# A change to a kernel

A Trainium2 kernel in Tile. Each change is traced through the code before it is run; then its result is given, and at the end why.

## The inputs

From the reference program:

~~~python
kernel_name = 'mk_decoder_preln_d2_seqx_r4_3a4373'
~~~

The reference program's inputs, by name, type and shape:

~~~text
x: float32 [16, 112, 256]
ctx_1024: float32 [16, 375, 256]
L0_attn_Wq: float32 [256, 256]
L0_attn_bq: float32 [256]
L0_attn_Wk: float32 [256, 256]
L0_attn_bk: float32 [256]
L0_attn_Wv: float32 [256, 256]
L0_attn_bv: float32 [256]
L0_attn_Wo: float32 [256, 256]
L0_attn_bo: float32 [256]
L0_xattn_W_Q: float32 [256, 256]
L0_xattn_b_Q: float32 [256]
L0_xattn_W_K: float32 [256, 256]
L0_xattn_b_K: float32 [256]
L0_xattn_W_V: float32 [256, 256]
L0_xattn_b_V: float32 [256]
L0_xattn_W_O: float32 [256, 256]
L0_xattn_b_O: float32 [256]
L0_ffn_gate_w: float32 [256, 16]
L0_ffn_gate_b: float32 [16]
L0_ffn_shared_wg: float32 [256, 128]
L0_ffn_shared_wu: float32 [256, 128]
L0_ffn_shared_wd: float32 [128, 256]
L0_ffn_experts_wg: float32 [16, 256, 128]
L0_ffn_experts_wu: float32 [16, 256, 128]
L0_ffn_experts_wd: float32 [16, 128, 256]
L1_attn_W_qkv: float32 [256, 3072]
L1_attn_W_out: float32 [1024, 256]
L1_xattn_g1: float32 [256]
L1_xattn_b1: float32 [256]
L1_xattn_g2: float32 [256]
L1_xattn_b2: float32 [256]
L1_xattn_Wq: float32 [256, 512]
L1_xattn_Wkv: float32 [256, 1024]
L1_xattn_Wout: float32 [512, 256]
L1_xattn_bout: float32 [256]
L1_ffn_router_w: float32 [256, 8]
L1_ffn_router_b: float32 [8]
L1_ffn_w_c_fc: float32 [8, 256, 1024]
L1_ffn_b_c_fc: float32 [8, 1, 1024]
L1_ffn_w_gate: float32 [8, 256, 1024]
L1_ffn_b_gate: float32 [8, 1, 1024]
L1_ffn_w_c_proj: float32 [8, 1024, 256]
L1_ffn_b_c_proj: float32 [8, 1, 256]
~~~

## The kernel

This version passes the check below. Parts that the changes do not touch are left out, as marked.

~~~python
from contextlib import ExitStack
import numpy as np
import concourse.bass as bass
import concourse.tile as tile
from concourse import mybir
from concourse._compat import with_exitstack
F32 = mybir.dt.float32
U32 = mybir.dt.uint32
AF = mybir.ActivationFunctionType
ALU = mybir.AluOpType
AX = mybir.AxisListType
PSUM = bass.MemoryType.PSUM
DRAM = bass.MemoryType.DRAM
B, L, D = 16, 112, 256
# ... lines 15 to 22 left out
E1, CAP, HF = 8, 33, 1024
HB = B // 2
P0 = 12
PB = CAP - P0
NA, NL = P0 * B, PB * B
RANKS = 4
# ... lines 29 to 31 left out
def _constants():
# ... lines 33 to 48 left out
    parts = {
# ... lines 50 to 56 left out
        "before": p[:, None] < np.arange(L)[None, :],
        "ones": np.ones((128, 128)),
        "rev16": rows(E0 - np.arange(E0)),
        "rev8": rows(E1 - np.arange(E1)),
        "io8": rows(np.arange(E1)),
# ... lines 62 to 76 left out
    at, out, o = {}, [], 0
    for name, a in parts.items():
        at[name] = (o, a.shape[1])
        out.append(np.asarray(a, np.float32))
# ... lines 81 to 84 left out
def tile_decoder(ctx: ExitStack, tc: tile.TileContext, t: dict, out: bass.AP):
# ... lines 86 to 88 left out
    cp = pool(ctx, "const", 1)
# ... lines 90 to 95 left out
        return banks.tile([128, 512], F32, tag="B", name="pT")
    mm = nc.tensor.matmul
    def mm_sum(o, terms):
        for i, (l, r) in enumerate(terms):
            mm(o, l, r, start=(i == 0), stop=(i == len(terms) - 1))
    def bcast(ap, n):
        return ap.unsqueeze(len(ap.shape)).to_broadcast(list(ap.shape) + [n])
    def over(ap, n):
        return ap.unsqueeze(1).to_broadcast([ap.shape[0], n, ap.shape[1]])
# ... lines 105 to 107 left out
    early = CONST_AT["before"][0]
# ... lines 109 to 114 left out
    def const(name, p=128):
        o, n = CONST_AT[name]
        return call[:p, o : o + n]
    ident = const("ident")
    ones = const("ones")
# ... lines 120 to 123 left out
    WR = 6144
    w_all = wp.tile([128, 3 * WR], F32, tag="w", name="w_all")
    def load_w(at, parts):
        views, o = [], at
        for w in parts:
# ... lines 129 to 131 left out
            views.append(v)
# ... lines 133 to 184 left out
    def normed(dst, src, mv, r):
        return nc.vector.tensor_scalar(dst, src, mv, r, ALU.subtract, ALU.mult)
    normed_last = []
# ... lines 188 to 190 left out
    def norm_one(lp, b, keep=None, affine=None, dst=None):
        if keep is None:
            mv = sm.tile([L, 2], F32, tag="nmv", name="nmv", bufs=4)
            r = sm.tile([L, 1], F32, tag="nr", name="nr", bufs=4)
        else:
            mv, r = keep[0][:, b, :], keep[1][:, b : b + 1]
        xn = lp.tile([L, D], F32, tag="xn", name="xn", bufs=2) if dst is None else dst
        stats_of(mv, x[:, b, :])
        rstd_pow(r, mv[:, 1:2])
        normed_last[:] = [normed(xn, x[:, b, :], mv[:, 0:1], r)]
        if affine is not None:
            mv2 = sm.tile([L, 2], F32, tag="nmv", name="nmv", bufs=4)
            r2 = sm.tile([L, 1], F32, tag="nr", name="nr", bufs=4)
            stats_of(mv2, xn)
            rstd_pow(r2, mv2[:, 1:2])
            normed(xn, xn, mv2[:, 0:1], r2)
        def to_xnT():
            pt = bank()
            for c in range(2):
                nc.tensor.transpose(pt[:, c * L : (c + 1) * L], xn[:, c * 128 : (c + 1) * 128], ident[:L, :L])
            if affine is None:
                nc.vector.tensor_copy(
                    xnT[:, :, b * L : (b + 1) * L], pt[:, : 2 * L].rearrange("p (c l) -> p c l", l=L)
                )
            else:
                for c in range(2):
                    nc.scalar.activation(
                        xnT[:, c, b * L : (b + 1) * L],
                        pt[:, c * L : (c + 1) * L],
                        AF.Identity,
                        bias=vec(affine[1] + c),
                        scale=vec(affine[0] + c),
                    )
        return to_xnT
    def xT(c, b, n=1):
# ... lines 226 to 233 stand in the diff
            m, at, oh = b1(f"m{k}"), b1(f"at{k}"), bn(f"oh{k}")
            eq = bn("eq")
            nc.vector.tensor_reduce(m, cur, AX.X, ALU.max)
            nc.vector.tensor_tensor(eq, cur, bcast(m, n), ALU.is_equal)
            nc.vector.tensor_tensor(eq, eq, over(rev, nb), ALU.mult)
            nc.vector.tensor_reduce(at, eq, AX.X, ALU.max)
            nc.vector.tensor_tensor(oh, eq, bcast(at, n), ALU.is_equal)
            got.append((oh, m))
            if k == 0:
                cur = bn("rest")
                nc.vector.scalar_tensor_tensor(
                    cur.rearrange("p b n -> p (b n)"),
                    oh.rearrange("p b n -> p (b n)"),
                    -BIG,
                    v.rearrange("p b n -> p (b n)"),
                    ALU.mult,
                    ALU.add,
                )
        return got
    ew = w_all[:, : E0 * 768]
    def load_expert(e):
        for i, n in enumerate(("wg", "wu")):
            v = ew[:, e * 768 : e * 768 + 512].rearrange("p (c n) -> p c n", c=2)
            nc.sync.dma_start(v[:, :, i * 128 : (i + 1) * 128], rows_of(t[f"L0_ffn_experts_{n}"][e]))
        nc.sync.dma_start(ew[:, e * 768 + 512 : (e + 1) * 768], t["L0_ffn_experts_wd"][e])
    w_sh = w_all[:, 2 * WR + 4096 : 2 * WR + 4864]
    for i, n in enumerate(("wg", "wu")):
        nc.sync.dma_start(
            w_sh[:, i * 256 : (i + 1) * 256].rearrange("p (c n) -> p c n", c=2), rows_of(t[f"L0_ffn_shared_{n}"])
        )
    nc.sync.dma_start(w_sh[:, 512:], t["L0_ffn_shared_wd"])
    RW = D + 2
    f0s = ExitStack()
    f0 = pool(f0s, "f0keep", 1)
# ... lines 268 to 273 left out
    def empty_rows():
        nc.gpsimd.memset(fill, 0.0)
        nc.gpsimd.tensor_copy(fill[:, D : D + 1], const("none_id"))
# ... lines 277 to 279 left out
    def swiglu(sp, pg, pu, n):
        sg = sp.tile([128, n], F32, tag=f"sg{n}", name="sg", bufs=3)
        nc.scalar.activation(sg, pg, AF.Silu)
        nc.vector.tensor_tensor(sg, sg, pu, ALU.mult)
        return sg
    AHEAD = (0, 4, 8, 12)
# ... lines 286 to 314 left out
    def k_ahead(i, m):
# ... lines 316 to 318 left out
        mm_sum(pk[:, :S], [(wkv_a[0][:, c, m * 128 : (m + 1) * 128], acTs[i][:, c, :]) for c in range(2)])
        nc.scalar.copy(akv[i][:, m, :], pk[:, :S])
        if m == 3:
            nc.scalar.dma_start(kd[AHEAD[i]], akv[i])
    def v_ahead(i, j):
# ... lines 324 to 330 left out
        mm_sum(pv[:KC, :], [(acTs[i][:, c, j * KC : (j + 1) * KC], wkv_a[0][:, c, 512:]) for c in range(2)])
        nc.scalar.copy(akv[i][:, j, :], pv[:KC, :])
# ... lines 333 to 345 left out
    def take(n):
        for _ in range(n):
            ahead.pop(0)()
# ... lines 349 to 352 left out
    one16 = const("one16")
    kz, qz, va, mx = [], [], [], []
    def x0_buffers(p):
        i = len(kz)
        one = lambda shape, name: p.tile(shape, F32, tag=f"{name}{i}", name=f"{name}{i}")
        kz.append(one([128, NQ, S], "kz"))
        qz.append(one([128, NQ, L], "qz"))
        va.append(one([KC, NKC, 16, 32], "va"))
        mx.append(one([L, NQ, 4, 32], "mx"))
# ... lines 362 to 367 left out
    def spread(dst, src):
# ... lines 369 to 373 left out
        return i_.ins
    cTs, kz_loaded = {}, {}
    def prep_c(b):
        cT = e0.tile([128, 2, S], F32, tag="cT", name="cT", bufs=1)
        for c in range(2):
# ... lines 379 to 383 left out
            nc.scalar.copy(cT[:, c, :], pt[:, :S])
        cTs[b] = cT
    def prep_q(b):
# ... lines 387 to 389 left out
        for hf in range(2):
            mm_sum(
# ... lines 392 to 394 left out
        for hf in range(2):
            nc.vector.tensor_scalar(
                qn[:, hf, :], pq[:, hf * L : (hf + 1) * L], vec(hf), 0.25, ALU.add, ALU.mult
            )
        spread(qz[b % 2], qn)
    def prep_k(b):
        cT = cTs[b]
        kn = e0.tile([128, 2, S], F32, tag="kn", name="kn", bufs=1)
        for hf in range(2):
            pk = bank()
            mm_sum(pk[:, :S], [(xwk[:, c, hf * 128 : (hf + 1) * 128], cT[:, c, :]) for c in range(2)])
            nc.scalar.activation(kn[:, hf, :], pk[:, :S], AF.Identity, bias=vec(2 + hf), scale=1.0)
        kz_loaded[b] = spread(kz[b % 2], kn)
    def prep_v(b):
        cT = cTs.pop(b)
        for j in range(NKC):
            pv = bank()
            mm_sum(pv[:KC, :D], [(cT[:, c, j * KC : (j + 1) * KC], xwv[:, c, :]) for c in range(2)])
# ... lines 413 to 419 left out
    with ExitStack() as ph:
        lp = pool(ph, "a0", 2)
# ... lines 422 to 428 left out
        tok, block = const("tok", L), const("block")
        heads = lambda a: a.rearrange("p (f h) -> p f h", f=2)
        qks, vas, v2s, qss, qfs, kvs, outs, mvs, xns = ({} for _ in range(9))
        kv2 = [l1.tile([128, 2, 2, 144], F32, tag=f"kv{i}", name=f"kv{i}") for i in range(2)]
        for kv in kv2:
            nc.vector.tensor_copy(
                kv[:, :, :, 136:].rearrange("p f s h -> p (f s) h"), over(block[:, 128:], 4)
# ... lines 436 to 443 left out
        def norm0(b):
            mv, r = mvs.pop(b)
            xns[b] = lp.tile([L, D], F32, tag="xn", name="xn", bufs=3)
            normed(xns[b], x[:, b, :], mv[:, 0:1], r)
            nc.gpsimd.tensor_add(x[:, b, :], x[:, b, :], bo2[:, 0, :])
        def norm0_T(b):
            xn = xns.pop(b)
            pt = bank()
            for c in range(2):
                nc.tensor.transpose(pt[:, c * L : (c + 1) * L], xn[:, c * 128 : (c + 1) * 128], ident[:L, :L])
            nc.scalar.copy(xnT[:, :, b * L : (b + 1) * L], pt[:, : 2 * L].rearrange("p (c l) -> p c l", l=L))
        def project0(b):
            pqk, pv = bank(), bank()
            for i, w in enumerate((wq, wk)):
                mm_sum(pqk[:L, i * D : (i + 1) * D], [(xT(c, b), w[:, c, :]) for c in range(2)])
            mm_sum(pv[:L, :D], [(xT(c, b), wv[:, c, :]) for c in range(2)])
# ... lines 460 to 466 left out
            nc.gpsimd.tensor_tensor(qk, qk, bcast(top, 16), ALU.subtract)
            nc.scalar.activation(qkf, qkf, AF.Exp)
            qks[b], vas[b] = qk, va
        def by_place(b):
# ... lines 471 to 479 left out
            nc.vector.tensor_tensor(rs, bcast(tok, 16), over(tot, 2), ALU.mult)
            v2 = lp.tile([L, 2, 2, 136], F32, tag="v2", name="v2")
            nc.scalar.copy(v2[:, :, :, 128:], rs.rearrange("p s (f h) -> p f s h", f=2))
            for s, e in enumerate((nc.vector, nc.gpsimd)):
                e.tensor_tensor(
# ... lines 485 to 487 left out
                    ALU.mult,
                )
            qss[b], v2s[b] = qs, v2
        def features(b):
            qs, v2, qk = qss.pop(b), v2s.pop(b), qks.pop(b)
# ... lines 493 to 499 left out
            nc.scalar.copy(qf.rearrange("p n l -> p (n l)"), pq[:, : 4 * L])
            kv = kv2[b % 2]
            for f in range(2):
# ... lines 503 to 510 left out
                nc.vector.tensor_tensor(
                    kv[:, f, :, :136], pk[:, :272].rearrange("p (s n) -> p s n", s=2), over(block, 2), ALU.mult
                )
            qfs[b] = qf
        def branches(b):
            qf, kv, va = qfs.pop(b), kv2[b % 2], vas.pop(b)
            po, pc = bank(), bank()
            for f in range(2):
                mm_sum(po[:L, f * 144 : (f + 1) * 144], [(qf[:, 2 * f + s, :], kv[:, f, s, :]) for s in range(2)])
            mm(pc[:L, :D], const("comp", L), va, start=True, stop=True)
            o3 = po[:L, :288].rearrange("p (f n) -> p f n", n=144)
            sums = const("sums", L)
# ... lines 523 to 525 left out
            zt = o3[:, :, 128:136]
            nc.vector.tensor_scalar(sq, o3[:, :, 136:], sums[:, 1:2], None, ALU.mult)
            nc.vector.scalar_tensor_tensor(zs[0], sq, EPS_Z, zt, ALU.mult, ALU.max)
            nc.vector.scalar_tensor_tensor(zs[1], sq, sums[:, 0:1], zt, ALU.mult, ALU.add)
# ... lines 530 to 534 left out
            nc.vector.tensor_tensor(
                a[:, 0, :].rearrange("p (f h m) -> p f h m", f=2, m=16),
                o3[:, :, :128].rearrange("p f (h m) -> p f h m", m=16),
                bcast(heads(sh[:, 0, :]), 16),
                ALU.mult,
            )
            nc.vector.tensor_tensor(
                a[:, 1, :].rearrange("p (h m) -> p h m", m=16),
                pc[:L, :D].rearrange("p (h m) -> p h m", m=16),
                bcast(sh[:, 1, :], 16),
                ALU.mult,
# ... lines 546 to 548 left out
        def out_T0(b):
            a = outs.pop(b)
# ... lines 551 to 553 left out
            nc.scalar.copy(attnT[:, :, :, b], pt[:, : 2 * L].rearrange("p (c l) -> p c l", l=L))
# ... lines 555 to 595 left out
    with ExitStack() as ph:
        lp = pool(ph, "x0", 2)
# ... lines 598 to 610 left out
        mvs, xns = {}, {}
# ... lines 612 to 617 left out
        def norm(b, dst=None):
            mv, r = mvs.pop(b)
            xn = lp.tile([L, D], F32, tag="xn", name="xn", bufs=2) if dst is None else dst
            normed(xn, x[:, b, :], mv[:, 0:1], r)
            xns[b] = xn
        def norm_T(b):
            xn = xns.pop(b)
            pt = bank()
            for c in range(2):
                nc.tensor.transpose(pt[:, c * L : (c + 1) * L], xn[:, c * 128 : (c + 1) * 128], ident[:L, :L])
# ... lines 628 to 631 left out
        def scores(b, g):
            ps = [bank() for _ in range(4)]
            for i in range(4):
                r = slice(32 * i, 32 * i + 32)
# ... lines 636 to 646 left out
        def weights(b, g, qm):
            pw = [bank() for _ in range(4)]
            for j in range(NKC):
                for i in range(4):
                    r = slice(32 * i, 32 * i + 32)
# ... lines 652 to 663 left out
        def values(b, g, pr):
# ... lines 665 to 676 left out
            nc.scalar.copy(oqs[b][:, g, :], po[:, :L])
        def divide(b):
            oq = oqs.pop(b)
# ... lines 680 to 686 left out
            nc.vector.tensor_tensor(
                o.rearrange("p (h d) -> p h d", d=16), p3[:, :, :16], bcast(rd, 16), ALU.mult
            )
            os_[b] = o
        def out_T(b):
            o = os_.pop(b)
# ... lines 693 to 696 left out
            nc.scalar.copy(oT, pt[:, : 2 * L].rearrange("p (c l) -> p c l", l=L))
            return oT
        def out_proj(b, oT):
            po = bank()
            mm_sum(po[:L, :D], [(oT[:, c, :], xwo[:, c, :]) for c in range(2)])
            nc.vector.tensor_add(x[:, b, :], x[:, b, :], po[:L, :D])
        def logits(b):
            pl = bank()
            mm_sum(pl[:L, :E0], [(xT(c, b), gate_w[:, c, :]) for c in range(2)])
            nc.vector.tensor_tensor(lg[:, b, :], pl[:L, :E0], gate_b, ALU.add)
        def out0(b):
# ... lines 708 to 713 left out
            mm_sum(po[:L, :D], terms)
            nc.vector.tensor_add(x[:, b, :], x[:, b, :], po[:L, :D])
        E = mybir.EngineType
        with tc.manual_schedule(engines={E.PE, E.DVE, E.Pool, E.SP}):
# ... lines 718 to 738 left out
            for n, (b, g) in enumerate(quads):
# ... lines 740 to 754 left out
                if b:
# ... lines 756 to 761 left out
                    if g == 3:
                        out_proj(b - 1, oT.pop(b - 1))
# ... lines 764 to 802 left out
    with ExitStack() as ph:
        lp = pool(ph, "f0", 2)
        l1 = pool(ph, "f0one", 1)
        one = lambda shape, name: l1.tile(shape, F32, tag=name, name=name)
        def shared_up(g):
            pg, pu = bank(), bank()
            for i, p in enumerate((pg, pu)):
                mm_sum(
# ... lines 811 to 827 left out
        kap.append(pool(ph, "ahead", 2))
        with tc.manual_schedule(engines={mybir.EngineType.PE, mybir.EngineType.DVE}):
# ... lines 830 to 833 left out
            (oh0, v0), (oh1, v1) = top_two(l1, lg, E0, const("rev16", L))
# ... lines 835 to 838 left out
            pc = bank()
            for i in range(2):
                mm(pc[:, i * L : (i + 1) * L], both[:, i * 128 : (i + 1) * 128], ones[:L, :L], start=True, stop=True)
# ... lines 842 to 845 left out
            nc.vector.tensor_copy(cnt.rearrange("p i l -> p (i l)"), pc[:, : 2 * L])
            take(1)
            pr = bank()
            later = const("later").rearrange("p (i n) -> p i n", i=2)
            mm_sum(
                pr[:L, : B * E0],
                [(const("before", L), both)] + [(cnt[:, i, :], later[:, i, :]) for i in range(2)],
            )
            pn = bank()
            mm_sum(pn[:L, :E0], [(cnt[:, i, :], const("same")) for i in range(2)])
# ... lines 856 to 859 left out
            nc.vector.tensor_copy(meta[:, :, :, 0], const("row_id", L).rearrange("p (k b) -> p k b", k=2))
# ... lines 861 to 866 left out
            nc.vector.tensor_tensor(
                nt, over(const("full", L), E0), bcast(pn[:L, :E0], NT // BLK), ALU.is_lt
            )
            nb, sb, end = one([L, E0], "nb"), one([L, E0], "sb"), one([L, E0], "end")
            nc.vector.tensor_reduce(nb, nt, AX.X, ALU.add)
            lo = one([L, E0, E0], "lo")
            nc.vector.tensor_tensor(
                lo, const("lower", L).rearrange("p (e f) -> p e f", f=E0), over(nb, E0), ALU.mult
# ... lines 875 to 877 left out
            nc.vector.scalar_tensor_tensor(
                pos, over(sb, B), float(BLK), pr[:L, : B * E0].rearrange("p (b n) -> p b n", n=E0), ALU.mult, ALU.add
            )
            slots = []
            for k, o in enumerate((oh0, oh1)):
                at, su = one([L, B], f"at{k}"), l1.tile([L, B], U32, tag=f"su{k}", name=f"su{k}")
                nc.vector.tensor_tensor(o, o, pos, ALU.mult)
                nc.vector.tensor_reduce(at, o, AX.X, ALU.add)
                nc.vector.tensor_copy(su, at)
                slots.append(su)
            nc.vector.tensor_add(end, sb, nb)
            eb = l1.tile([1, NB0, E0], F32, tag="eb", name="eb")
            nc.vector.tensor_tensor(
                eb, over(end[:1], NB0), bcast(const("io_blk", 1), E0), ALU.is_le
# ... lines 892 to 894 left out
            nc.vector.tensor_scalar(ebs, ebs, float(E0 - 1), 768.0, ALU.min, ALU.mult)
# ... lines 896 to 899 left out
            def scatter(group, dst, at, src):
# ... lines 901 to 905 left out
                ).ins
                tc.declare_no_dep(i, group=group, reason="rows of their own")
                tc.add_to_no_dep_group(group, i)
                names[group].append(i.name)
            def after_all(group, i):
                for n in names[group]:
                    tc.add_manual_dep(
                        i.ins, n, mybir.DependencyInfo(mybir.DependencyClass.Sync, mybir.DependencyReason.DATA), reason="rows"
# ... lines 914 to 926 left out
        with tc.manual_schedule(engines={mybir.EngineType.PE, mybir.EngineType.DVE}):
            xbs, xTs, cols, acts, aTs = {}, {}, {}, {}, {}
            def fetch(j):
                if j < stop:
# ... lines 931 to 934 left out
                    if j in (12, 17, 22):
                        with tc.issue_after(got.ins):
                            w_qkv.extend(load_w(2 * WR + 2048 * i, [t["L1_attn_W_qkv"][i]]))
# ... lines 938 to 943 left out
            def up(j):
                cols[j] = nc.tensor.value_load(ebi[0:1, j : j + 1], min_val=0, max_val=(E0 - 1) * 768)
                xt = xTs.pop(j)
                pu = bank()
                mm_sum(
# ... lines 949 to 952 left out
            def turn_act(j):
                pt = bank()
                nc.tensor.transpose(pt[:, :BLK], acts.pop(j), ident)
                aTs[j] = lp.tile([128, BLK], F32, tag="aT", name="aT", bufs=3)
                nc.scalar.copy(aTs[j], pt[:, :BLK])
            def down(j):
                xb = xbs.pop(j)
                po = bank()
                mm(po[:, :D], aTs.pop(j), ew[:, bass.ds(cols.pop(j) + 512, D)], start=True, stop=True)
# ... lines 962 to 965 left out
                nc.vector.tensor_scalar(own, xb[:, D : D + 1], 2.0 * NT - 0.5, float(j * BLK), ALU.is_gt, ALU.mult)
# ... lines 967 to 991 left out
    rp = pool(ctx, "route", 1)
# ... lines 993 to 997 left out
    FFN1_W = [t["L1_ffn_w_c_fc"], t["L1_ffn_w_gate"], t["L1_ffn_w_c_proj"]]
    def load_ffn1(n, ks=(0, 1, 2)):
        units = ffn1_units + ffn1_more
        if n >= len(units):
            return
        by_rank, e = units[n]
        o = (n + 1) % 2 * WR
        if 0 in ks:
            w_ffn1[n] = []
            if by_rank:
                ids[e] = nc.sync.value_load(rank_ids[0][0:1, e : e + 1], min_val=0, max_val=E1 - 1)
        for k in ks:
            w = FFN1_W[k]
            c, m = w.shape[1] // 128, w.shape[2]
            at = o + k * 2 * HF
            v = w_all[:, at : at + c * m].rearrange("p (c n) -> p c n", c=c)
            if by_rank:
                nc.sync.dma_start(v, w[bass.ds(ids[e], 1)].rearrange("e (c p) n -> p (e c) n", p=128))
            else:
                nc.sync.dma_start(v, rows_of(w[e]))
            w_ffn1[n].append(v)
    w_ffn1, ids, rank_ids = {}, {}, []
    mv1 = cp.tile([L, B, 2], F32, tag="mv1", name="mv1")
    r1 = cp.tile([L, B], F32, tag="r1", name="r1")
    lg1 = cp.tile([L, B, E1], F32, tag="lg1", name="lg1")
    prob = [cp.tile([L, B], F32, tag=f"prob{k}", name=f"prob{k}") for k in range(2)]
    place = [cp.tile([L, B], F32, tag=f"place{k}", name=f"place{k}") for k in range(2)]
    pos1 = [rp.tile([L, B], F32, tag=f"pos1{k}", name=f"pos1{k}") for k in range(2)]
    exp1 = [rp.tile([L, B], F32, tag=f"exp1{k}", name=f"exp1{k}") for k in range(2)]
    need = rp.tile([L, E1], F32, tag="need", name="need")
    nc.gpsimd.memset(need, 0.0)
    first_in = rp.tile([128, 2, E1, P0, B], F32, tag="first_in", name="first_in")
    more_in = w_all[:, 2 * WR : 2 * WR + 2 * E1 * NL]
    more_at = more_in.rearrange("p (c e s b) -> p c e s b", c=2, e=E1, b=B)
    def logits1(b):
# ... lines 1033 to 1058 stand in the diff
                nc.vector.scalar_tensor_tensor(to, ei, float(CAP), pos, ALU.mult, ALU.add)
                nc.vector.scalar_tensor_tensor(to, to, 1.0, ok, ALU.add, ALU.mult)
                nc.gpsimd.tensor_scalar(kept, pos, float(CAP - 1), None, ALU.min)
        def counts():
            p0, ex = prob[0][:, bs], prob[1][:, bs]
            nc.vector.tensor_sub(ex, v1, v0)
            nc.scalar.activation(ex, ex, AF.Exp)
# ... lines 1066 to 1073 stand in the diff
                nc.vector.tensor_scalar(more, pos1[k][:, bs], P0 - 0.5, None, ALU.is_gt)
                nc.vector.tensor_tensor(tmp, (oh0, oh1)[k], bcast(more, E1), ALU.mult)
# ... lines 1076 to 1082 stand in the diff
        for c in range(2):
# ... lines 1084 to 1090 stand in the diff
        slots = const("slots", L)[:, 1:]
        dm = lp.tile([L, E1 * CAP], F32, tag="dm", name="dm", bufs=2)
        d1 = lp.tile([L, E1 * CAP], F32, tag="d1", name="d1", bufs=1)
        nc.vector.tensor_scalar(d1, slots, place[0][:, b : b + 1], None, ALU.is_equal)
        nc.vector.scalar_tensor_tensor(dm, slots, place[1][:, b : b + 1], d1, ALU.is_equal, ALU.add)
        if xn is None:
            xn = lp.tile([L, D], F32, tag="xn", name="xn", bufs=2)
            normed(xn, x[:, b, :], mv1[:, b, 0:1], r1[:, b : b + 1])
        return dm, xn
    xn15 = w_all[:L, 3 * WR - D :]
    with ExitStack() as ph:
        lp = pool(ph, "a1", 2)
        w_q, w_k, w_v = w_qkv
        bout = lp.tile([L, D], F32, tag="bout", name="bout", bufs=1)
        nc.gpsimd.dma_start(bout, t["L1_xattn_bout"].partition_broadcast(L))
        rows = lambda k: slice(64 * k, 64 * k + 64)
        late = []
        def evac(n, dst, src):
            if n % 2:
                nc.scalar.copy(dst, src)
            else:
                nc.vector.tensor_copy(dst, src)
        def project(oT, w, n_c, b, **ln):
            po = bank()
            mm_sum(po[:L, :D], [(oT[:, c, :], w[:, c, :]) for c in range(n_c)])
            nc.vector.tensor_add(x[:, b, :], x[:, b, :], po[:L, :D])
            late.append(norm_one(lp, b, **ln))
        qk1, v1 = {}, {}
        def pieces1(g):
            p, u = g // 2, g % 2
            def qk_piece(i, m0):
                if (i, m0) == (0, 0):
                    qk1[g] = lp.tile([128, 2, 4, 2 * L], F32, tag="qk", name="qk")
                w = w_q if i == 0 else w_k
                pq = bank()
                for m in range(2):
                    c0 = (4 * u + m0 + m) * 128
                    mm_sum(
# ... lines 1129 to 1137 left out
            def v_piece(i):
# ... lines 1139 to 1141 left out
                mm_sum(pv[:L, :], [(xT(c, 2 * p + i), w_v[:, c, u * 512 : (u + 1) * 512]) for c in range(2)])
# ... lines 1143 to 1146 left out
        def scores1(g, i):
            ps = [bank() for _ in range(2)]
# ... lines 1149 to 1163 left out
            for k in range(2):
                nc.gpsimd.tensor_tensor(pr[:, k], pr[:, k], bcast(den[:, k, :], L), ALU.mult)
# ... lines 1166 to 1204 left out
        def c_piece(b, c):
            if c == 0:
                fetch(own.index(b) + 2)
# ... lines 1208 to 1217 left out
        def k_piece(b, m):
# ... lines 1219 to 1221 left out
            mm_sum(pk[:, :S], [(wkv[:, c, m * 128 : (m + 1) * 128], cTs[b][:, c, :]) for c in range(2)])
            nc.scalar.copy(kTs[b][:, m, :], pk[:, :S])
        def v_piece(b, j):
# ... lines 1225 to 1227 left out
            mm_sum(pv[:KC, :], [(cTs[b][:, c, j * KC : (j + 1) * KC], wkv[:, c, 512:]) for c in range(2)])
            nc.vector.tensor_copy(vs[b][:, j, :], pv[:KC, :])
        def q_piece(g, m):
# ... lines 1231 to 1233 left out
            mm_sum(pq[:, : 2 * L], [(wq[:, c, m * 128 : (m + 1) * 128], xT(c, 2 * g, 2)) for c in range(2)])
            nc.scalar.mul(qTs[g][:, m, :], pq[:, : 2 * L], 0.125)
        def scores(b, u):
            ps = [bank() for _ in range(4)]
# ... lines 1238 to 1250 left out
            for i in range(4):
# ... lines 1252 to 1260 left out
                if i % 2:
                    nc.vector.reciprocal(den[:, i - 1 : i + 1], den[:, i - 1 : i + 1])
                    for n in (i - 1, i):
                        nc.gpsimd.tensor_scalar(pr[:, n, :], pr[:, n, :], den[:, n : n + 1], None, ALU.mult)
# ... lines 1265 to 1298 left out
        def flush(n):
            while len(late) > n:
                late.pop(0)()
        def combine(b):
# ... lines 1303 to 1307 left out
            return i.ins
# ... lines 1309 to 1313 left out
        with tc.manual_schedule(engines={mybir.EngineType.PE}):
            for b in range(4):
                got = combine(b)
                late.append(norm_one(lp, b))
            with tc.issue_after(got):
# ... lines 1319 to 1321 left out
                load_ffn1(0)
            flush(2)
            todo = [f for g in range(G) for f in pieces1(g)]
            do(todo[:9])
            todo = todo[9:] + x1_first
            flush(0)
            pr = scores1(0, 0)
            units = [(g, i) for g in range(G) for i in range(2)]
            for n, (g, i) in enumerate(units):
                nxt = scores1(*units[n + 1]) if n + 1 < len(units) else None
                k = 3 if n < 29 or n == 30 else 1
                if n == 0:
                    do(todo[:k])
                pT = turned1(pr)
                if n < 31:
                    flush(0)
                if n % 2 == 0 and n // 2 + 4 < B:
                    got = combine(n // 2 + 4)
                    late.append(norm_one(lp, n // 2 + 4))
                if n and units[n - 1][0] % 2:
                    b = 2 * (units[n - 1][0] // 2) + units[n - 1][1]
                    project(oT1.pop(b), w_o, 8, b, affine=(4, 6))
                if n == 25:
                    with tc.issue_after(got):
                        fetch(0)
                        fetch(1)
                if n == 30:
                    k_load(0)
                    v_load(0)
                if n:
                    do(todo[:k])
                todo = todo[k:]
                values1(g, i, pT)
                pr = nxt
            do(todo)
# ... lines 1357 to 1370 stand in the diff
                pT = turned(pr)
                pr = scores(*units[n + 1]) if n + 1 < len(units) else None
                if u == 0:
                    nc.gpsimd.tensor_add(x[:, b, :], x[:, b, :], bout)
                made = b + 1 < B and b + 1 not in AHEAD
                if made and u == 0 and b:
                    c_piece(b + 1, 0)
                    c_piece(b + 1, 1)
                if b + 1 in AHEAD and u == 0:
                    k_load(b + 1)
                    v_load(b + 1)
                if after:
                    after.pop(0)()
                if late and n:
                    flush(0)
                    if b:
                        after.append(lambda b=b - 1: routed(b))
                if u == 0 and b:
                    project(oT2.pop(b - 1), wo, 4, b - 1, keep=(mv1, r1))
                if b % 2 and b + 1 < B:
                    q_piece((b + 1) // 2, 2 * u)
                    q_piece((b + 1) // 2, 2 * u + 1)
                if made:
                    if u == 0:
                        k_piece(b + 1, 0)
                        k_piece(b + 1, 1)
                        v_piece(b + 1, 0)
                    else:
                        v_piece(b + 1, 1)
                        v_piece(b + 1, 2)
                        k_piece(b + 1, 2)
                        k_piece(b + 1, 3)
# ... lines 1403 to 1410 stand in the diff
        lp = pool(ph, "f1", 2)
        l1 = pool(ph, "f1one", 1)
        one = lambda shape, name: l1.tile(shape, F32, tag=name, name=name)
        NJ = HF // 128
        KA, KL = E1 * P0, RANKS * PB
        oT_first = xnT.rearrange("p c n -> p (c n)")[:, : 2 * B * KA].rearrange("p (c b s) -> p c b s", c=2, b=B)
        oT_more = one([128, 2, B, KL], "oT_more")
        units = ffn1_units + ffn1_more
        cols, hTs = {}, {}
        def ranks():
            pn = bank()
            mm(pn[:, :E1], ones[:L, :], need, start=True, stop=True)
            key, rank, ids_f = one([128, E1], "key"), one([128, E1], "rank"), one([128, E1], "ids_f")
            sq = lambda name: one([128, E1, E1], name)
            cmp, at_rank = sq("cmp"), sq("at_rank")
            io8 = const("io8")
            nc.vector.scalar_tensor_tensor(key, pn[:, :E1], float(E1), const("rev8"), ALU.mult, ALU.add)
            nc.vector.tensor_tensor(cmp, over(key, E1), bcast(key, E1), ALU.is_gt)
            nc.vector.tensor_reduce(rank, cmp, AX.X, ALU.add)
            nc.vector.tensor_tensor(at_rank, over(rank, E1), bcast(io8, E1), ALU.is_equal)
            nc.vector.tensor_tensor(cmp, at_rank, over(io8, E1), ALU.mult)
            nc.vector.tensor_reduce(ids_f, cmp, AX.X, ALU.add)
            u = lambda name, w: l1.tile([1, w], U32, tag=name, name=name)
            ids_u, cols_u, n_u = u("ids_u", E1), u("cols_u", E1), u("n_u", 1)
            nc.vector.tensor_copy(ids_u, ids_f[:1])
            nc.vector.tensor_scalar(cols_u, ids_f[:1], float(NL), None, ALU.mult)
            rank_ids.extend((ids_u, cols_u, n_u))
            has = one([1, E1], "has")
            nc.vector.tensor_scalar(has, key[:1], E1 + 0.5, None, ALU.is_gt)
            n_f = one([1, 1], "n_f")
            nc.vector.tensor_reduce(n_f, has, AX.X, ALU.add)
            nc.vector.tensor_copy(n_u, n_f)
            return rank, at_rank
        v_r = one([128, E1, 2 * NJ + 2], "v_r")
        def bias_of(r):
            def part(o, n, at):
                def f():
                    w = l1.tile([128, NJ, E1], F32, tag="vw", name="vw")
                    src = vT[:, at : at + E1 * n].rearrange("p (e j) -> p j e", j=n)
                    nc.vector.tensor_tensor(w[:, :n, :], src, over(ranked[1][:, r, :], n), ALU.mult)
                    nc.vector.tensor_reduce(v_r[:, r, o : o + n], w[:, :n, :], AX.X, ALU.add)
                return f
            return [part(0, NJ, 12), part(NJ, NJ, n_v), part(2 * NJ, 2, v_o)]
        idx = [one([L, B], f"idx{k}") for k in range(2)]
        def first_idx(k):
            lt = one([L, B], "lt")
            nc.vector.scalar_tensor_tensor(idx[k], exp1[k], float(P0), pos1[k], ALU.mult, ALU.add)
            nc.vector.tensor_scalar(lt, pos1[k], P0 - 0.5, None, ALU.is_lt)
            nc.vector.scalar_tensor_tensor(idx[k], idx[k], 1.0, lt, ALU.add, ALU.mult)
        def more_idx(k, group):
            lt, rk, w = one([L, B], "lt"), one([L, B], "rk"), one([L, B, E1], "rkw")
            nc.vector.tensor_tensor(w, over(const("io8", L), B), bcast(exp1[k], E1), ALU.is_equal)
            nc.vector.tensor_tensor(w, w, over(ranked[0][:L], B), ALU.mult)
            nc.vector.tensor_reduce(rk, w, AX.X, ALU.add)
            nc.vector.scalar_tensor_tensor(idx[k], rk, float(PB), pos1[k], ALU.mult, ALU.add)
            nc.vector.tensor_scalar(lt, pos1[k], P0 - 0.5, None, ALU.is_gt)
            nc.vector.scalar_tensor_tensor(idx[k], idx[k], float(P0 - 1 + group * KL), lt, ALU.subtract, ALU.mult)
        def share_jobs(to, width, made):
            slots = const("slots", L)[:, 1 : width + 1]
            at = {}
            def shares(g, k):
                w = lp.tile([L, 4, KA], F32, tag=f"share{k}", name=f"share{k}")
                at[g, k] = w[:, :, :width]
                bs = slice(4 * g, 4 * g + 4)
                nc.vector.tensor_tensor(at[g, k], over(slots, 4), bcast(idx[k][:, bs], width), ALU.is_equal)
                nc.vector.tensor_tensor(at[g, k], at[g, k], bcast(prob[k][:, bs], width), ALU.mult)
            def both(g):
                nc.vector.tensor_add(at[g, 0], at[g, 0], at[g, 1])
            def turned(g):
                pt = bank()
                for i in range(4):
                    nc.tensor.transpose(pt[:width, i * L : (i + 1) * L], at[g, 0][:, i, :], ident[:L, :L])
                nc.scalar.copy(to[:width, 4 * g : 4 * g + 4, :].rearrange("p b l -> p (b l)"), pt[:width, : 4 * L])
            jobs = [lambda k=k: made(k) for k in range(2)]
            for g in range(B // 4):
                jobs += [lambda g=g: shares(g, 0), lambda g=g: shares(g, 1), lambda g=g: both(g)]
                jobs.append(lambda g=g: turned(g))
            return jobs
        def hidden(n, j):
            by_rank, e = units[n]
            wf, wg, _ = w_ffn1[n]
# ... lines 1492 to 1506 left out
            ps = [bank() for _ in range(2)]
            for p, w in zip(ps, (wf, wg)):
                mm_sum(p[:, :N], [(w[:, c, j * 128 : (j + 1) * 128], rhs(c)) for c in range(2)])
# ... lines 1510 to 1512 left out
            nc.vector.scalar_tensor_tensor(hT[:, j, :N], ps[0][:, :N], bias[0], gt[:, :N], ALU.add, ALU.mult)
# ... lines 1514 to 1516 left out
        def outputs(n):
            by_rank, e = units[n]
            wo, hT = w_ffn1[n][2], hTs.pop(n)
            N = NL if by_rank else NA
            for m in range(2):
                po = bank()
                mm_sum(po[:, :N], [(wo[:, j, m * 128 : (m + 1) * 128], hT[:, j, :N]) for j in range(NJ)])
                if by_rank:
                    dst = oT_more[:, m, :, e % RANKS * PB : (e % RANKS + 1) * PB]
                    bias = v_r[:, e, 2 * NJ + m : 2 * NJ + m + 1]
                else:
                    dst, bias = oT_first[:, m, :, e * P0 : (e + 1) * P0], vec(v_o + 2 * e + m)
                nc.scalar.activation(
                    dst, po[:, :N].rearrange("p (s b) -> p b s", b=B), AF.Identity, bias=bias, scale=1.0
                )
        got = {}
        def turn_rows(oT, width, g):
            pt = bank()
            for i in range(2):
                for m in range(2):
                    o = (2 * i + m) * 128
                    nc.tensor.transpose(pt[:width, o : o + 128], oT[:, m, 2 * g + i, :], ident)
            got[g] = lp.tile([KA, 2, D], F32, tag="rows", name="rows", bufs=4)
            (nc.scalar.copy if g % 2 else nc.vector.tensor_copy)(
                got[g][:width].rearrange("p i d -> p (i d)"), pt[:width, : 2 * D]
            )
        def add_rows(share_T, width, g):
            rows = got.pop(g)
            po = bank()
            for i in range(2):
                mm(po[:L, i * D : (i + 1) * D], share_T[:width, 2 * g + i, :], rows[:width, i, :], start=True, stop=True)
            xb = x[:, 2 * g : 2 * g + 2, :].rearrange("p b d -> p (b d)")
            nc.vector.tensor_add(xb, xb, po[:L, :])
        def store(g):
            for i, e in enumerate((nc.sync, nc.scalar)):
                e.dma_start(out[2 * g + i], x[:, 2 * g + i, :])
        share_first, share_more = one([KA, B, L], "share_first"), one([KA, B, L], "share_more")
        G2 = B // 2
        def all_rows(oT, share_T, width, last=None):
            for g in range(G2 + 2):
                if g < G2:
                    turn_rows(oT, width, g)
                if g > 1:
                    add_rows(share_T, width, g - 2)
# ... lines 1561 to 1587 stand in the diff
            for n in range(len(ffn1_units) + 1):
                last = n == len(ffn1_units)
                if n:
                    load_ffn1(n + 1, (0, 1)) if n + 1 < len(ffn1_units) else None
                for j in range(1 if last else NJ):
                    if not last:
                        hidden(n, j)
                    if j == 0 and n:
                        outputs(n - 1)
                        load_ffn1(n + 1, (2,)) if n + 1 < len(ffn1_units) else None
                    if jobs:
                        jobs.pop(0)()
                    if n == len(ffn1_units) - 1 and j > 1:
                        for g in ((j - 2,) if j < 6 else (2 * j - 8, 2 * j - 7)):
                            turn_rows(oT_first, KA, g)
                            if g > 1:
                                add_rows(share_first, KA, g - 2)
            for g in range(G2 - 2, G2):
                add_rows(share_first, KA, g)
            all_rows(oT_more, share_more, KL, store)
        n_ranks = nc.values_load(rank_ids[2][0:1, 0:1], min_val=0, max_val=E1)
        with tc.If(n_ranks > RANKS):
            with tc.manual_schedule(engines={mybir.EngineType.DVE, mybir.EngineType.PE}):
                for r in range(RANKS, E1):
                    for f in bias_of(r):
                        f()
                for f in share_jobs(share_more, KL, lambda k: more_idx(k, 1)):
                    f()
                for i in range(len(ffn1_more)):
                    n = len(ffn1_units) + i
                    load_ffn1(n)
                    for j in range(NJ):
                        hidden(n, j)
                    outputs(n)
                all_rows(oT_more, share_more, KL, store)
# ... lines 1623 to 1643 left out
~~~

## The check

Each version is built for the chip and then run in the instruction-level simulator with its race detector on. The run must end, and the outputs must be finite and agree with the reference within bounds. A version can fail by a data race, a semaphore race, a deadlock, NaN or inf, wrong values, a read of memory that it has not written, or a refusal by the build. The simulator fills memory that was never written with NaN and refuses most reads of bytes that still belong to an earlier tile. Tile gives a tile its slot at its first write; tiles of one tag take their slots in the order in which the code first writes them, while other ready work may be reordered; a deadlock over slots is found when the kernel is built.

## Change 1, to the kernel above

~~~diff
--- before.py
+++ after.py
@@ -226,8 +226,8 @@
         return xnT[:, c, b * L : (b + n) * L]
     def top_two(lp, v, n, rev):
         nb = v.shape[1]
-        bn = lambda name: lp.tile([L, nb, n], F32, tag=f"tt_{name}", name=name, bufs=1)
-        b1 = lambda name: lp.tile([L, nb], F32, tag=f"tt_{name}", name=name, bufs=1)
+        bn = lambda name: lp.tile([L, max(nb, 4), n], F32, tag=f"tt_{name}", name=name, bufs=1)[:, :nb]
+        b1 = lambda name: lp.tile([L, max(nb, 4)], F32, tag=f"tt_{name}", name=name, bufs=1)[:, :nb]
         got = []
         cur = v
         for k in range(2):
@@ -1033,26 +1033,27 @@
         pl = bank()
         mm_sum(pl[:L, :E1], [(xT(c, b), router_w[:, c, :]) for c in range(2)])
         nc.vector.tensor_tensor(lg1[:, b, :], pl[:L, :E1], router_b, ALU.add)
-    def route1(lp, q):
-        bs = slice(4 * q, 4 * q + 4)
+    def route1(lp, b0, nb):
+        bs = slice(b0, b0 + nb)
+        EB = nb * E1
         (oh0, v0), (oh1, v1) = top_two(lp, lg1[:, bs, :], E1, const("rev8", L))
         oh = [o.rearrange("p b n -> p (b n)") for o in (oh0, oh1)]
         def places():
             pc = bank()
             before = const("before", L)
-            mm_sum(pc[:L, : 4 * E1], [(before, oh[0])])
-            mm_sum(pc[:L, 4 * E1 : 8 * E1], [(before, oh[1]), (ones[:L, :L], oh[0])])
-            b1 = lambda name: lp.tile([L, 4], F32, tag=f"rt_{name}", name=name, bufs=1)
-            tmp = lp.tile([L, 4, E1], F32, tag="rt_tmp", name="tmp", bufs=1)
+            mm_sum(pc[:L, :EB], [(before, oh[0])])
+            mm_sum(pc[:L, EB : 2 * EB], [(before, oh[1]), (ones[:L, :L], oh[0])])
+            b1 = lambda name: lp.tile([L, 4], F32, tag=f"rt_{name}", name=name, bufs=1)[:, :nb]
+            tmp = lp.tile([L, 4, E1], F32, tag="rt_tmp", name="tmp", bufs=1)[:, :nb]
             for k in range(2):
                 pos, ok = b1(f"pos{k}"), b1(f"ok{k}")
                 o3 = (oh0, oh1)[k]
                 kept, ei = pos1[k][:, bs], exp1[k][:, bs]
                 nc.vector.tensor_tensor(
-                    tmp, o3, pc[:L, 4 * k * E1 : 4 * (k + 1) * E1].rearrange("p (b n) -> p b n", n=E1), ALU.mult
+                    tmp, o3, pc[:L, k * EB : (k + 1) * EB].rearrange("p (b n) -> p b n", n=E1), ALU.mult
                 )
                 nc.vector.tensor_reduce(pos, tmp, AX.X, ALU.add)
-                nc.vector.tensor_tensor(tmp, o3, over(const("io8", L), 4), ALU.mult)
+                nc.vector.tensor_tensor(tmp, o3, over(const("io8", L), nb), ALU.mult)
                 nc.vector.tensor_reduce(ei, tmp, AX.X, ALU.add)
                 nc.vector.tensor_scalar(ok, pos, CAP - 0.5, None, ALU.is_lt)
                 to = place[k][:, bs]
@@ -1066,8 +1067,8 @@
             nc.vector.tensor_scalar(p0, ex, 1.0, None, ALU.add)
             nc.vector.reciprocal(p0, p0)
             nc.vector.tensor_mul(ex, ex, p0)
-            b1 = lambda name: lp.tile([L, 4], F32, tag=f"rt_{name}", name=name, bufs=1)
-            tmp = lp.tile([L, 4, E1], F32, tag="rt_tmp", name="tmp", bufs=1)
+            b1 = lambda name: lp.tile([L, 4], F32, tag=f"rt_{name}", name=name, bufs=1)[:, :nb]
+            tmp = lp.tile([L, 4, E1], F32, tag="rt_tmp", name="tmp", bufs=1)[:, :nb]
             sums = lp.tile([L, E1], F32, tag="rt_sums", name="sums", bufs=1)
             for k in range(2):
                 more = b1(f"more{k}")
@@ -1076,7 +1077,7 @@
                 nc.vector.tensor_reduce(sums, tmp.rearrange("p b n -> p n b"), AX.X, ALU.add)
                 nc.vector.tensor_add(need, need, sums)
         return places, counts
-    def dispatch1(lp, b, made=None):
+    def dispatch1(lp, b, made=None, copies=(nc.vector.tensor_copy, nc.scalar.copy)):
         if made is None:
             return dispatch1(lp, b, slot_rows(lp, b))
         dm, xn = made
@@ -1084,7 +1085,7 @@
             pe = bank()
             mm(pe[:, : E1 * CAP], xn[:, c * 128 : (c + 1) * 128], dm, start=True, stop=True)
             src = pe[:, : E1 * CAP].rearrange("p (e s) -> p e s", s=CAP)
-            copy = nc.scalar.copy if c else nc.vector.tensor_copy
+            copy = copies[c]
             copy(first_in[:, c, :, :, b], src[:, :, :P0])
             copy(more_at[:, c, :, :, b], src[:, :, P0:])
     def slot_rows(lp, b, xn=None):
@@ -1357,14 +1358,18 @@
             pr = scores(0, 0)
             project(oT1.pop(B - 1), w_o, 8, B - 1, affine=(4, 6))
             after = []
+            ENDS = (2, 6, 10, 14, 15)
+            done = []
             def routed(b):
+                done.append(b)
                 logits1(b)
-                if b % 4 == 3:
-                    q = b // 4
-                    places, counts = route1(rp, q)
+                if b in ENDS:
+                    q = ENDS.index(b)
+                    b0 = ENDS[q - 1] + 1 if q else 0
+                    places, counts = route1(rp, b0, b + 1 - b0)
                     after.append(places)
-                    if q < B // 4 - 1:
-                        after.extend(lambda b=b: dispatch1(lp, b) for b in range(4 * q, 4 * q + 4))
+                    if b < B - 1:
+                        after.extend(lambda b=b: dispatch1(lp, b) for b in range(b0, b + 1))
                     after.append(counts)
             units = [(b, u) for b in range(B) for u in range(2)]
             for n, (b, u) in enumerate(units):
@@ -1403,8 +1408,7 @@
                 values(b, u, pT)
         project(oT2.pop(B - 1), wo, 4, B - 1, keep=(mv1, r1), dst=xn15)
         load_ffn1(1)
-        after.append(lambda: routed(B - 1))
-        while len(after) > 1:
+        while B - 2 not in done or len(after) > 3:
             after.pop(0)()
     cstack.close()
     with ExitStack() as ph:
@@ -1561,27 +1565,25 @@
                     if last:
                         last(g - 2)
         with tc.manual_schedule(engines={mybir.EngineType.DVE, mybir.EngineType.PE}):
+            two = {}
+            for b in (B - 3, B - 2):
+                two[b] = lp.tile([L, D], F32, tag="xn", name="xn", bufs=2)
+                with tc.issue_after(normed_last[0].ins):
+                    nc.gpsimd.tensor_scalar(
+                        two[b], x[:, b, :], mv1[:, b, 0:1], r1[:, b : b + 1], ALU.subtract, ALU.mult
+                    )
+            made = {b: slot_rows(lp, b, two[b]) for b in (B - 3, B - 2)}
             late.pop(0)()
-            xns = {}
-            with tc.issue_after(normed_last[0].ins):
-                for b in range(B - 4, B - 1):
-                    xns[b] = lp.tile([L, D], F32, tag="xn", name="xn", bufs=3)
-                    nc.gpsimd.tensor_scalar(
-                        xns[b], x[:, b, :], mv1[:, b, 0:1], r1[:, b : b + 1], ALU.subtract, ALU.mult
-                    )
-            xns[B - 1] = xn15
-            after.pop(0)()
-            while len(after) > 1:
-                after.pop(0)()
-            made = {b: slot_rows(lp, b, xns[b]) for b in (B - 4, B - 3)}
-            for b in range(B - 4, B):
-                dispatch1(lp, b, made.pop(b))
-                if b + 2 < B:
-                    made[b + 2] = slot_rows(lp, b + 2, xns[b + 2])
+            routed(B - 1)
+            _, _, counts_a, places, counts_b = after
+            dispatch1(lp, B - 3, made[B - 3], (nc.scalar.copy,) * 2)
+            places()
+            dispatch1(lp, B - 2, made[B - 2], (nc.scalar.copy,) * 2)
+            dispatch1(lp, B - 1, slot_rows(lp, B - 1, xn15))
             ranked = []
-            jobs = [after.pop(0)] + share_jobs(share_first, KA, first_idx)
-            jobs.insert(4, lambda: ranked.extend(ranks()))
-            jobs[5:5] = bias_of(0)
+            jobs = [counts_a, counts_b] + share_jobs(share_first, KA, first_idx)
+            jobs.insert(5, lambda: ranked.extend(ranks()))
+            jobs[6:6] = bias_of(0)
             for r in range(1, RANKS):
                 jobs += bias_of(r)
             jobs += share_jobs(share_more, KL, lambda k: more_idx(k, 0))
~~~

### Trace

1. The diff in order.
   - `top_two`: the tiles `tt_*` become at least 4 wide in the batch dim and are sliced to `[:, :nb]`. They keep `bufs=1`.
   - `route1(lp, b0, nb)`: groups of variable size. `EB = nb * E1` gives the columns of bank `pc`, and `rt_*` tiles are sliced to `nb`.
   - `counts`: same slicing for `rt_more*` and `rt_tmp`.
   - `dispatch1`: a `copies` pair replaces the fixed choice of copy engine.
   - a1 loop: `ENDS = (2, 6, 10, 14, 15)`, list `done`, and dispatches queued for every group that ends before 15.
   - a1 tail: `routed(B - 1)` is no longer queued. The drain runs until 14 is done and three entries remain.
   - f1 head: tiles `xn` for 13 and 14 on GpSimd, `slot_rows` for both, `routed(15)`, then a five-way unpack of `after`. `counts_a` and `counts_b` go to the front of `jobs`.

2. Shapes. Group sizes are 3, 4, 4, 4, 1. The call in f0 has nb = 16, so `max(16, 4)` leaves it as it was. For nb = 3, `oh0` is `[L, 4, 8][:, :3]`. The `"p b n -> p (b n)"` merge has strides 8 and 1 with a count of 3, so it is one run of 24. For nb = 1 it is one run of 8, and `b1` gives `[L, 1]`, which `bcast(m, n)` extends to `[L, 1, 8]`. The shapes agree.

3. Bank `pc`. For nb = 1 the k = 0 group writes columns 0:8 and the k = 1 group columns 8:16, and the reads use `k * EB : (k + 1) * EB`, which are the same columns. Does the second group's `start` spoil the first? The Trainium skill's PSUM page says `first_mm` clears bits over the bank, not data, and the first group was complete. This closes. `rt_tmp` columns are written by `tensor_tensor(tmp, ...)` for exactly nb rows before the reduce.

4. `dispatch1`. `copies[c]` with the default gives VectorE for c = 0 and ScalarE for c = 1, as before. `(nc.scalar.copy,) * 2` puts both on ScalarE, which may read PSUM and write SBUF. Legal.

5. The queue, by hand. `routed(b - 1)` is appended at n = 2b + 1, after that trip's pop.
   - n = 3 appends r0, n = 4 pops it. r1 goes at 6, r2 at 8. r2 appends places, d0, d1, d2, counts, popped at n = 9 to 13. Meanwhile r3, r4, r5 are appended.
   - n = 14 r3, 15 r4, 16 r5, 17 r6. r6 appends places, d3 to d6, counts; r7 follows. Those six are popped at n = 18 to 23, with r8, r9, r10 added behind.
   - n = 24 r7, 25 r8, 26 r9, 27 r10. At that pop r11 is in the queue, so it becomes r11, places, d7, d8, d9, d10, counts, then r12. n = 28 r11, 29 places, 30 d7, 31 d8.
   - After n = 31: d9, d10, counts(7..10), r12, r13, r14.

   For the first four groups, then, `counts` of a group runs before the next group's `top_two`.

6. The drain `while B - 2 not in done or len(after) > 3`. It pops d9, d10, counts, r12, r13, r14. r14 appends places, d11, d12, d13, d14, counts: six entries. Three more pops run places, d11, d12. Left: d13, d14, counts(11..14). `lp` in those dispatch lambdas is late-bound, but each one that runs does so while `lp` is the a1 pool, and d13 and d14 are discarded. Does the unpack fit? `routed(B - 1)` finds 15 in `ENDS`, with q = 4, b0 = 15, nb = 1. It appends only `places` and `counts`, because `b < B - 1` is false. Five entries meet five names.

7. Data for 13 and 14. `two[13]` and `two[14]` fill the two `xn` slots. Their `mv1`, `r1` columns come from `project(..., keep=(mv1, r1))` in a1. `place[k][:, 13:15]` was written by places(11..14) in the drain. `dm` has two slots: the third, for 15, needs the matmuls of `dispatch1(lp, B - 3, ...)`, which stand earlier on PE. `d1` has one slot, and its reader follows directly on VectorE. `xn15` is written by the last `project`. No cycle in these.

8. Tiles held by `counts_a`. Question: does anything reuse its tiles before it runs? It was made by `route1(rp, 11, 4)` and closes over that call's `oh0, oh1, v0, v1`. It reads `nc.vector.tensor_sub(ex, v1, v0)` and `nc.vector.tensor_tensor(tmp, (oh0, oh1)[k], bcast(more, E1), ALU.mult)`. Here v0 is tile `tt_m0`, v1 `tt_m1`, and the masks are `tt_oh0`, `tt_oh1`, all in pool `rp` with `bufs=1`.

   In f1 the code order is: `routed(B - 1)`, which calls `top_two(rp, ...)` at once; then `places()`; then dispatches; then `jobs`, whose entry 0 is `counts_a`. `top_two` asks for a new `tt_m0` from `rp` and its first write is `nc.vector.tensor_reduce(m, cur, AX.X, ALU.max)`. That needs the single slot of tag `tt_m0`. The slot is free only after every accessor of the old tile, and one of those is `counts_a`'s `tensor_sub(ex, v1, v0)`.

9. Can `counts_a` go first? The whole f1 block stands under `tc.manual_schedule(engines={mybir.EngineType.DVE, mybir.EngineType.PE})`, so VectorE instructions keep the order in which the code writes them. `tensor_reduce(m, ...)` of `routed(15)` is before `tensor_sub(ex, v1, v0)` of `counts_a`, both on VectorE. The first waits for a slot that the second must release, and the second stands behind the first. `tt_oh0` and `tt_oh1` have the same cycle.

   Does the widening of `top_two` give a second slot? `max(nb, 4)` changes only the size, and `bufs=1` stands in both lambdas. The wider size lets the groups share the one slot. The earlier version had no such overlap: its only pending `counts` at that point was the one made by `routed(15)` itself.

10. Remaining places. `places` of 15 reads the new `oh` tiles and `rt_*` tiles in sequence. `counts_b` reads the new tiles, which nothing replaces later. `ranks` is inserted at index 5, after both counts, so `need` would be complete. `first_in` for all batches is written before `hidden`. No further fault shows.

11. Weighing. The queue arithmetic, the slices and the operands all hold. The one fault is the order of `routed(B - 1)` before `counts_a` over single-slot tiles `tt_m0`, `tt_m1`, `tt_oh0`, `tt_oh1` on an engine held in code order. It does not depend on timing, and slot allocation meets it while the kernel is built. The forecast is a deadlock over slots.

Verdict before the run: it deadlocks (chance of passing: 4 in 100).

### Result

The version deadlocked.

~~~text
DeadlockException: Deadlock detected!
Tile m0_14999 (needed by I-15003, InstTensorReduce from kernel.py::236) is waiting for a slot of tag 'tt_m0' of pool 'route' (bufs=1); all of that tag's slots are held by m0_14890.
If the tiles on a line above must be live at the same time, raise bufs= for their tag or give some of them another tag.
  line 1642, in kernel: with tile.TileContext(nc) as tc:
~~~

## Trying a fix

Steps 8 and 9 found it: `m0_14999` is the new `tt_m0` of `routed(B - 1)`, and `m0_14890` is group 11 to 14's, still owed the read in `counts_a`. The repair can put that read before line 236's `InstTensorReduce` on VectorE; calling `counts_a` first needs no second slot.

~~~diff
--- before.py
+++ after.py
@@ -1575,6 +1575,7 @@
             made = {b: slot_rows(lp, b, two[b]) for b in (B - 3, B - 2)}
             late.pop(0)()
+            after.pop()()
             routed(B - 1)
-            _, _, counts_a, places, counts_b = after
+            _, _, places, counts_b = after
             dispatch1(lp, B - 3, made[B - 3], (nc.scalar.copy,) * 2)
             places()
@@ -1582,5 +1583,5 @@
             dispatch1(lp, B - 1, slot_rows(lp, B - 1, xn15))
             ranked = []
-            jobs = [counts_a, counts_b] + share_jobs(share_first, KA, first_idx)
+            jobs = [counts_b] + share_jobs(share_first, KA, first_idx)
             jobs.insert(5, lambda: ranked.extend(ranks()))
             jobs[6:6] = bias_of(0)
~~~

After the drain `after` holds d13, d14 and the pending counts, so `after.pop()` takes the counts; `routed(B - 1)` then leaves four entries for four names. The last reads of `tt_m0`, `tt_m1`, `tt_oh0` and `tt_oh1` now precede their replacement. No tile is added. `ranks` still follows both counts, one job later relative to its neighbours. The main risk is a fault in left-out lines that the deadlock hid. Chance of passing: 85 in 100.

The patched version passed the check.

The run confirms that the build no longer meets the slot deadlock and that the version passes in the simulator; the patched version was not run on a chip. The patch cures the fault and keeps the smaller last group. It gives up one part of the change: the counts of 11 to 14 no longer wait in `jobs`, but stand ahead of the last group's routing.

## Why change 1 failed

The rule is in the message and in the check's statement on slots: a one-slot tile is replaced only after its last use, so where that use and the new tile's first write stand on one engine held in code order, the use must be written first.

Before the change the queue protected these lines. It ran first in, first out, so each older group's `counts` was popped before the next group's `top_two`, and the only `counts` pending after `routed(B - 1)` belonged to the newest group.

On a chip. The build stops while the instructions are being ordered, so no program exists and nothing reaches a chip.

The trace in hindsight. Steps 8 and 9 decided it, and the message confirms tag and pool. Step 5 is false in "For the first four groups, then, `counts` of a group runs before the next group's `top_two`": the count is three. Groups 0 to 2, 3 to 6 and 7 to 10 run theirs in time; the fourth, 11 to 14, is left pending, as steps 6 and 8 show. The queue in steps 5 and 6 recounts correctly: six entries after `routed(14)`, three popped, three left, five to unpack.

Step 9's same cycle on `tt_oh0` and `tt_oh1` follows from the code, but no run tested it alone: the message lists only `tt_m0`, and the patched version moves all these readers together. Step 8 gives the code order in f1 slightly wrong: `dispatch1(lp, B - 3, ...)` stands between `routed(B - 1)` and `places()`, not after `places()`; the cycle does not depend on it. Step 9's "The wider size lets the groups share the one slot" gives the wrong reason: tiles of one tag share its slots, sized to the largest of them, and the verdict does not rest on it. No second fault was named, and none showed in the patched version.

To carry over. When deferred closures are regrouped, list for each tag which pending closures still use its tiles. If all `bufs` slots are held at the tag's next first write, at least one holder's remaining uses must be able to finish without that write; on one engine held in code order, they must be written before it.
